# A change to a kernel

A Trainium2 kernel in raw Bass. Each change is traced through the code before it is run; then its result is given, and at the end why.

## The inputs

The reference program's inputs, by name, type and shape:

~~~text
x: float32 [4, 56, 56, 128]
L0_conv_ln1_w: float32 [128]
L0_conv_ln1_b: float32 [128]
L0_conv_w_qkv: float32 [128, 384]
L0_conv_b_qkv: float32 [384]
L0_conv_rpb: float32 [4, 49]
L0_conv_w_proj: float32 [128, 128]
L0_conv_b_proj: float32 [128]
L0_conv_ln2_w: float32 [128]
L0_conv_ln2_b: float32 [128]
L0_conv_w_fc1: float32 [128, 512]
L0_conv_b_fc1: float32 [512]
L0_conv_w_fc2: float32 [512, 128]
L0_conv_b_fc2: float32 [128]
L1_attn_Wq: float32 [128, 128]
L1_attn_bq: float32 [128]
L1_attn_Wk: float32 [128, 128]
L1_attn_bk: float32 [128]
L1_attn_Wv: float32 [128, 128]
L1_attn_bv: float32 [128]
L1_ffn_sigma: float32 [16]
L1_ffn_phi: float32 [4096, 16]
L1_ffn_M_u: float32 [4, 3, 128, 128]
L1_ffn_M_phi_plus: float32 [4, 16, 128, 128]
L1_ffn_M_phi_minus: float32 [4, 16, 128, 128]
L1_ffn_log_weights: float32 [4]
L1_ffn_gumbel: float32 [4]
~~~

## The kernel

This version passes the check below. Parts that the changes do not touch are left out, as marked.

~~~python
import concourse.bass as bass
from concourse import mybir
from concourse.alu_op_type import AluOpType as ALU
from contextlib import ExitStack
import numpy as np
F32 = mybir.dt.float32
BF16 = mybir.dt.bfloat16
I32 = mybir.dt.int32
ACT = mybir.ActivationFunctionType
NB, T, C, NH, HD = 4, 3136, 128, 4, 32
G = 98
NJ = 8
# ... lines 13 to 16 left out
FC, NCH, SLOTS = 28, 28, 784
TERMS = [(0, 0), (0, 1), (1, 0), (0, 2), (1, 1), (2, 0), (1, 2)]
KT = 16 * len(TERMS) + 6
NT = 49
LEAD = 9
# ... lines 22 to 29 left out
        self.buf, self.at = buf, 0
# ... lines 31 to 43 left out
def spread_steps(plan, at, *events):
    plan.setdefault(at, []).extend(events)
def order_ab():
    early, late = {}, {}
    for b in range(NB):
        for J in range(NJ):
# ... lines 50 to 58 left out
            if J == NJ - 1:
# ... lines 60 to 62 left out
                for i in range(NJ):
# ... lines 64 to 66 left out
                    if b == 0 and i % 4 == 3:
                        spread_steps(early, a1 + 4, ("x_again", i // 4))
    p = LEAD + NT * 3 + 1
    spread_steps(late, p, ("p_load", 0))
    spread_steps(late, p + 2, ("p_pick", 0))
    for c in range(5):
        spread_steps(late, p + 4 + 5 * c, ("p_mix", c))
        spread_steps(late, p + 7 + 5 * c, ("p_split", c))
    spread_steps(late, p + 30, ("p_root", 0))
# ... lines 76 to 81 stand in the diff
        n = u - LEAD
        if u == 3:
# ... lines 84 to 87 left out
        for lag, k in ((5, "out"), (4, "keep"), (3, "v_load")):
# ... lines 89 to 110 left out
def last_block(i):
    return min(NJ - 1, (8 * i + 10) // 7)
class Front:
    def __init__(self, nc, ctx, D, S, chains):
        self.D, self.S = D, S
        self.vc, self.gc = chains["dve"], chains["pool"]
        self.order = order_ab()
        self.banks = bank_table(self.order)
        sb = lambda name, shape, dt=F32: ctx.enter_context(nc.sbuf_tensor(name, shape, dt))
        self.psum = D["psum"]
        self.XR = sb("XR", [G, 3 * NJ, 512])
# ... lines 122 to 137 left out
        self.rs = z.part([NB * NJ, 4], G)
        self.nw = [z.part([4, 4], G) for _ in range(8)]
# ... lines 140 to 155 left out
        self.mp, self.mm, self.dif = (A[:, 1024 + 512 * i:1536 + 512 * i] for i in range(3))
        self.mo = [A[:, 2560 + 256 * i:2816 + 256 * i].bitcast(BF16) for i in range(2)]
        self.vp = [A[:, 784 * i:784 * i + 784].bitcast(BF16) for i in range(3)]
        self.vd = K0[0:G, 0:1792].rearrange("p (a x) -> p a x", a=8)
        self.ph = K0[0:G, 1792:2816].rearrange("p (a m k) -> p a m k", a=8, m=4)
# ... lines 161 to 166 stand in the diff
        return self.row(g).rearrange("j (m c) -> j m c", m=4)
    def bank(self, e, k, n, f=0):
# ... lines 169 to 176 left out
    def tensor(self, e):
        S = self.S
        po, pC = self.psum[6], self.psum[7]
        for k, n in self.order:
# ... lines 181 to 198 left out
            elif k == "scores":
                b, i, jx = n // NT, n // 7 % 7, n % 7
                if jx == 0:
                    e.wait_ge(S["spread"], n // 7 + 1)
                    e.wait_ge(S["k"], NJ * b + last_block(i) + 1)
                if n >= 2:
                    e.wait_ge(S["lmax"], n - 1)
# ... lines 206 to 219 left out
            elif k == "out":
# ... lines 221 to 225 left out
                vc, pt = self.VC[n % 4], self.PT[n % 3]
# ... lines 227 to 232 left out
            elif k == "m_proj":
                b, J = n // NJ, n % NJ
# ... lines 235 to 242 left out
            elif k == "m_turn":
                e.wait_ge(S["xnm"], n + 1)
                self.turn_rows(e, self.bank(e, k, n), self.XNm).then_inc(S["tm"], 1)
# ... lines 246 to 259 left out
            elif k == "m_cov":
                b, J = n // NJ, n % NJ
# ... lines 262 to 282 left out
            elif k == "a_apply":
                p = self.bank(e, k, n)
                e.wait_ge(S["xta"], n + 1)
                e.wait_ge(S["kvw"], 2 * (n // NJ) + 2)
                for m in range(4):
# ... lines 288 to 293 stand in the diff
                e.wait_ge(S["d_vd"], 16 * (n + 1))
                for a in range(8):
                    ins = e.matmul(p[:, 0:224], self.ph[:, a, :, :], self.vd[:, a, :], start=a == 0, stop=a == 7)
                ins.then_inc(S["vmul"], 1)
    def scalar(self, e):
        S, col = self.S, self.col
        for k, n in self.order:
# ... lines 301 to 318 left out
            elif k == "q_query":
                b, J = n // NJ, n % NJ
# ... lines 321 to 328 left out
            elif k == "q_key":
                b, J = n // NJ, n % NJ
                if J == 0 and b < 2:
                    e.wait_ge(S["kzero"], b + 1)
                if J == 0 and b >= 2:
                    e.wait_ge(S["scores"], NT * (b - 1))
# ... lines 335 to 375 left out
            elif k == "a_kv":
                e.wait_ge(S["cov"], NJ * n + NJ)
                if n:
                    e.wait_ge(S["addkv"], NJ * n)
                e.activation(self.kv[:, 0, :], self.psum[7][:, 0:128], ACT.Copy)
                e.activation(self.kv[:, 4, 0:1], self.psum[7][:, 128:129], ACT.Copy).then_inc(S["kvc"], 1)
            elif k == "a_turn":
# ... lines 383 to 386 left out
                e.activation(self.XTa[n % 2], p[:, 0:392], ACT.Copy).then_inc(S["xta"], 1)
            elif k == "p_pick":
                e.wait_ge(S["pz"], 1)
                e.activation(self.tm[:, 4:8], self.tm[:, 0:4], ACT.Exp, accum_out=self.tm[:, 17:18]).then_inc(S["pexp"], 1)
            elif k == "p_split":
                for par in range(2 if n < 4 else 1):
                    src, wide = (self.mp, self.dif)[par] if n < 4 else self.mm, 512 if n < 4 else 384
                    for i in range(3):
# ... lines 395 to 397 left out
                        else:
                            e.wait_ge(S["resid"], 2 * (2 * n + par) + i)
                        if t >= 2:
                            e.wait_ge(S[f"d_mo{t % 2}"], 16 * (t // 2))
                        e.activation(self.mo[t % 2][:, 0:wide], src[:, 0:wide], ACT.Copy).then_inc(S["cast"], 1)
            elif k == "p_root":
                for i in range(2):
                    if i == 0:
                        e.wait_ge(S["d_phi"], 16 * 12)
# ... lines 407 to 412 stand in the diff
                    e.wait_ge(S["root"], 2)
                else:
                    e.wait_ge(S["vcut"], n)
                p = self.psum[(0, 1, 5)[self.banks[k, n, 0][0]]]
                e.activation(self.vf, p[:, 0:224], ACT.Copy, scale=self.sg[:, 2:3]).then_inc(S["vf"], 1)
    def moments(self, v, k, g):
        ch, w = self.vc, self.nw[2 * k + g % 2]
        if g >= 2:
            v.wait_ge(self.S[f"rstd{k}"], g - 1)
        for m in range(4):
            ins = v.bn_stats(self.st[:, m, :], self.row(g)[:, 128 * m:128 * m + 128])
        ch.tick(ins)
# ... lines 425 to 433 left out
        v.tensor_scalar(self.rs[:, g, :].bitcast(I32), w[:, 1, :].bitcast(I32), -1, 0x5f3759df,
                        ALU.mult, ALU.add).then_inc(self.S[f"var{k}"], 1)
    def normed(self, v, g, x):
        for m in range(4):
            ins = v.tensor_scalar(x[:, m, 0:128], self.row(g)[:, 128 * m:128 * m + 128],
                                  self.mv[:, g, m, 0:1], self.rs[:, g, m:m + 1], ALU.subtract, ALU.mult)
        return ins
    def vector(self, v):
        S, ch = self.S, self.vc
        for k, n in self.order:
            if k == "setup" and n == 0:
                v.wait_ge(S["one0"], 1)
            elif k == "q_stats":
                if n < 24 and n % NJ == 0:
                    v.wait_ge(S[f"d_x{n // NJ}"], 16)
# ... lines 449 to 451 left out
            elif k == "q_value":
# ... lines 453 to 458 left out
                v.tensor_tensor(self.VS[n % 2].rearrange("j (m c) -> j m c", m=4), p[0:G, :].rearrange("j (m c) -> j m c", m=4),
                                self.rowb[0:G, 0:1, :].broadcast_to([G, 4, 128]), ALU.add).then_inc(S["v"], 1)
            elif k == "smax":
# ... lines 462 to 472 left out
                ins.then_inc(S["lmax"], 1)
# ... lines 474 to 519 left out
            elif k == "a_sum":
# ... lines 521 to 524 left out
                v.tensor_tensor(kv[:, 3, :], kv[:, 3, :], p[:, 0:128], ALU.add).then_inc(S["kvs"], 1)
# ... lines 526 to 532 left out
            elif k == "a_apply":
# ... lines 534 to 536 left out
                v.tensor_tensor(self.row(n), self.row(n), p[0:G, :], ALU.add).then_inc(S["t2"], 1)
                v.wait_ge(S["t2"], n + 1)
                self.moments(v, 3, n)
            elif k == "a_unorm":
# ... lines 541 to 543 left out
                self.normed(v, n, self.XNu[n % 2]).then_inc(S["xnu"], 1)
# ... lines 545 to 548 left out
            elif k == "p_split":
                for par in range(2 if n < 4 else 1):
                    src, wide = (self.mp, self.dif)[par] if n < 4 else self.mm, 512 if n < 4 else 384
                    for i in range(2):
                        t = 3 * (2 * n + par) + i
                        v.wait_ge(S["cast"], t + 1)
                        v.tensor_tensor(src[:, 0:wide], src[:, 0:wide], self.mo[t % 2][:, 0:wide], ALU.subtract).then_inc(S["resid"], 1)
            elif k == "p_root":
                sg = self.sg
                for i in range(2):
# ... lines 559 to 564 left out
                    ch.tick(v.tensor_tensor(sg[:, 3:4], sg[:, 3:4], s, ALU.mult))
                    v.wait_ge(ch.sem, ch.n)
# ... lines 567 to 572 stand in the diff
                    v.wait_ge(S["d_mo0"], 16 * 14)
                    v.wait_ge(S["d_mo1"], 16 * 13)
                v.wait_ge(S["vf"], n + 1)
                ch.tick(v.tensor_copy(self.vp[0][:, cs], self.vf))
                for i in (1, 2):
                    v.wait_ge(ch.sem, ch.n)
                    ch.tick(v.tensor_tensor(self.vf, self.vf, self.vp[i - 1][:, cs], ALU.subtract))
                    v.wait_ge(ch.sem, ch.n)
                    ins = v.tensor_copy(self.vp[i][:, cs], self.vf)
                    if i == 1:
                        ch.tick(ins)
                ins.then_inc(S["vcut"], 1)
    def pick(self, v):
        S, ch, w, lg, tm, mk = self.S, self.vc, self.D["wsel"], self.lg, self.tm, self.mk
        z, y, eq, h = tm[:, 0:4], tm[:, 4:8], tm[:, 8:12], tm[:, 12:16]
        v.wait_ge(S["d_pick"], 48)
        ch.tick(v.tensor_tensor(z, lg[:, 0:4], lg[:, 4:8], ALU.add))
        v.wait_ge(ch.sem, ch.n)
        ch.tick(v.reduce_max(tm[:, 16:17], z, mybir.AxisListType.X))
        v.wait_ge(ch.sem, ch.n)
        v.tensor_scalar(z, z, tm[:, 16:17], None, ALU.subtract).then_inc(S["pz"], 1)
        v.wait_ge(S["pexp"], 1)
        ch.tick(v.reciprocal(tm[:, 18:19], tm[:, 17:18]))
# ... lines 596 to 616 left out
    def mix(self, v, c):
        S, w = self.S, self.D["wsel"]
        for half, dst in enumerate((self.mp, self.mm) if c < 4 else (self.mm,)):
# ... lines 620 to 622 left out
            for i in range(4):
# ... lines 624 to 630 left out
                else:
                    ins = v.scalar_tensor_tensor(dst[:, 0:wide], self.ML[ld % 2][:, 0:wide], w[:, i:i + 1], dst[:, 0:wide],
                                                 ALU.mult, ALU.add)
                ins.then_inc(S["mixed"], 1)
        if c < 4:
            if c:
                v.wait_ge(S["cast"], 6 * c)
            v.wait_ge(S["mixed"], 10 * c + 8)
            v.tensor_tensor(self.dif, self.mp, self.mm, ALU.subtract).then_inc(S["mixed"], 1)
            v.wait_ge(S["mixed"], 10 * c + 9)
            v.tensor_tensor(self.mp, self.mp, self.mm, ALU.add).then_inc(S["mixed"], 1)
    def inverse_root(self, q, k, g):
        ch, w, y = self.gc, self.nw[2 * k + g % 2], self.rs[:, g, :]
        q.wait_ge(self.S[f"var{k}"], g + 1)
        for i in range(3):
            ch.tick(q.tensor_tensor(w[:, 2, :], y, y, ALU.mult))
            q.wait_ge(ch.sem, ch.n)
            ch.tick(q.tensor_tensor(w[:, 2, :], w[:, 2, :], w[:, 0, :], ALU.mult))
            q.wait_ge(ch.sem, ch.n)
            ch.tick(q.tensor_scalar(w[:, 2, :], w[:, 2, :], -0.5, 1.5, ALU.mult, ALU.add))
# ... lines 651 to 655 left out
        if k == 0:
            m_ = self.mv[:, g, :, 0]
            ch.tick(q.tensor_tensor(m_, m_, y, ALU.mult))
            q.wait_ge(ch.sem, ch.n)
            ins = q.tensor_scalar(m_, m_, -1.0, None, ALU.mult)
        ins.then_inc(self.S[f"rstd{k}"], 1)
    def gpsimd(self, q):
        S, ch = self.S, self.gc
        for k, n in self.order:
            if k == "setup" and n == 0:
                q.memset(self.biasN, BIG).then_inc(S["big"], 1)
                q.memset(self.XNc[:, :, 128:129], 1.0).then_inc(S["one0"], 1)
                q.memset(self.SB[0], 0.0).then_inc(S["zero"], 1)
# ... lines 669 to 685 left out
            elif k == "spread":
                b, i = n // 7, n % 7
                q.wait_ge(S["q"], NJ * b + (8 * i + 7) // 7 + 1 if i < 6 else NJ * b + NJ)
# ... lines 689 to 692 left out
                src = self.qT[b % 2].rearrange("c (r w) -> c r w", w=56)[:, 8 * i:8 * i + 8, :].rearrange(
# ... lines 694 to 703 left out
            elif k == "m_proj":
# ... lines 705 to 707 left out
                q.tensor_tensor(self.rows(n), self.rows(n), self.rowb[0:G, 1:2, :].broadcast_to([G, 4, 128]),
                                ALU.add).then_inc(S["addp"], 1)
                self.inverse_root(q, 1, n)
            elif k == "m_norm":
                q.wait_ge(S["xnm"], n + 1)
                q.tensor_tensor(self.rows(n), self.rows(n), self.rowb[0:G, 2:3, :].broadcast_to([G, 4, 128]),
                                ALU.add).then_inc(S["addf"], 1)
# ... lines 715 to 719 left out
            elif k == "a_norm":
                q.wait_ge(S["xna"], n + 1)
                q.wait_ge(S["kvw"], 2 * (n // NJ) + 2)
                q.tensor_tensor(self.rows(n), self.rows(n), self.kv[0:G, 4:5, :].broadcast_to([G, 4, 128]),
                                ALU.add).then_inc(S["addkv"], 1)
            elif k == "a_apply":
                self.inverse_root(q, 3, n)
            elif k == "p_load":
                q.wait_ge(S["scores"], 3 * NT)
                q.memset(self.sg, 1.0)
                q.memset(self.ph, 0.0).then_inc(S["pset"], 1)
# ... lines 731 to 736 stand in the diff
            "(J r) w c -> (J r w c)", r=7).rearrange("(J j x) -> j J x", J=NJ, j=G)[:, J0:J1, :])
    n_rest = 16 * (2 + 4 + 5 + 3 + 3)
    def setup(self, e, part):
        S, D, col = self.S, self.D, self.col
        zero = self.SB[0].rearrange("p a b -> p (a b)")
        biasD = D["biasD"]
        if part == 0:
            self.load_x(e, 0, 0, NJ).then_inc(S["d_x0"], 16)
# ... lines 745 to 751 left out
        elif part == 1:
            e.wait_ge(S["d_big"], 16)
            for h in range(NH):
                for qi in range(8):
                    dst = bass.AP(biasD.tensor, h * 12544 + qi * 1582, [[197, 8], [14, 7], [1, 7]])
                    src = bass.AP(D["rpb"].tensor, h * 49, [[0, 8], [7, 7], [1, 7]])
                    e.dma_start(dst, src).then_inc(S["d_rpb"], 16)
# ... lines 759 to 768 left out
        else:
            self.load_x(e, 1, 0, NJ).then_inc(S["d_x1"], 16)
# ... lines 771 to 781 left out
            self.load_x(e, 2, 0, NJ).then_inc(S["d_x2"], 16)
    def sync(self, e):
        S, D = self.S, self.D
        for k, n in self.order:
            if k == "setup":
                self.setup(e, n)
            elif k == "q_value":
                b, J = n // NJ, n % NJ
# ... lines 790 to 792 left out
            elif k == "v_load":
# ... lines 794 to 800 left out
                if n >= 4:
                    e.wait_ge(S["pv"], n - 3)
                for c in range(2):
                    e.dma_start(self.VC[n % 4][:, c, :], D["Vd"][b, 8 * i + 7 * c:8 * i + 7 * c + 7, 8 * jx:8 * jx + 14, :]
                                ).then_inc(S[f"d_vc{n % 4}"], 16)
# ... lines 806 to 812 stand in the diff
                e.dma_start(D["Un"][b, G * J:G * J + G, :].rearrange("j (m c) -> j m c", m=4),
                            self.XNu[n % 2][:, :, 0:128]).then_inc(S[f"d_un{n % 2}"], 16)
            elif k == "x_again":
                e.wait_ge(S["d_t2a" if n == 0 else "d_t2b"], 64)
                self.load_x(e, 3, 4 * n, 4 * n + 4).then_inc(S[f"d_x{3 + n}"], 16)
            elif k == "p_load":
                e.wait_ge(S["scores"], 3 * NT)
                e.dma_start(self.lg[:, 0:4], row_of(D["log_w"])).then_inc(S["d_pick"], 16)
                e.dma_start(self.lg[:, 4:8], row_of(D["gumbel"])).then_inc(S["d_pick"], 16)
                e.dma_start(self.mk, D["c_msk"].rearrange("(o i) j -> o i j", o=1).broadcast_to([128, 4, 8])).then_inc(S["d_pick"], 16)
                e.wait_ge(S["pset"], 1)
                for q in range(4):
                    e.dma_start(self.sg[32 * q:32 * q + 16, 0:1], col_of(D["sigma"])).then_inc(S["d_phi"], 16)
                phv = D["phi"][0:3136].rearrange("(a j m) k -> j a m k", j=G, m=4)
                for a in range(8):
                    e.dma_start(self.ph[:, a, :, 0:16], phv[:, a]).then_inc(S["d_phi"], 16)
            elif k == "p_mix":
                flat = lambda a: a.rearrange("k d e -> (k d e)").rearrange("(p x) -> p x", p=128)
                for half, M in enumerate((D["M_pp"], D["M_pm"]) if n < 4 else (D["M_u"],)):
                    for i in range(4):
# ... lines 833 to 838 left out
                        src = flat(M[i])[:, 512 * n:512 * n + 512] if n < 4 else flat(M[i])
                        e.dma_start(self.ML[ld % 2][:, 0:512 if n < 4 else 384], src).then_inc(S[f"d_ml{ld % 2}"], 16)
            elif k == "p_split":
                for par in range(2 if n < 4 else 1):
                    for i in range(3):
                        t = 3 * (2 * n + par) + i
                        e.wait_ge(S["cast"], t + 1)
                        if n < 4:
                            dst = D["Mbf"][par, i].rearrange("k x -> (k x)").rearrange("(p x) -> p x", p=128)[:, 512 * n:512 * n + 512]
# ... lines 848 to 853 stand in the diff
                e.dma_start(self.vd, D["c_vdft"][:, :, 224 * n:224 * n + 224]).then_inc(S["d_vd"], 16)
            elif k == "p_store":
                e.wait_ge(S["vcut"], 7)
                for i, (_, v) in enumerate(TERMS):
                    for q in range(4):
                        e.dma_start(D["VbD"][q % 2, 16 * i:16 * i + 16, :, 56 * (q // 2):56 * (q // 2) + 56],
                                    self.vp[v][32 * q:32 * q + 16, :].rearrange("k (c x) -> k c x", c=NCH)).then_inc(S["d_vb"], 16)
FRONT_SIGNALS = ("""
    big one0 zero kzero qbias bias spread scores lmax prob pn turn keep pv orow
    tq xnq xtq qmm q kmm k vmm v proj x1 addp xnm addf tm xtm fc1 hid fc2 x2 xnc cov
    kvc kv1 kvmm kvb kv2 kvsum kvs kvw xna ta xta app addkv t2 xnu
# ... lines 865 to 871 stand in the diff
        self.D, self.S, self.f = D, S, front
        XR, W = front.XR, front.W
        self.psum = D["psum"]
        self.F = XR[:, 8:24, :].rearrange("p a b -> p (a b)")[:, 0:6272].rearrange("p (c a x) -> p c a x", c=2, a=4)
        self.U = [v.rearrange("d (s m r) -> d s m r", m=4, r=2)
                  for v in (front.kP[1].rearrange("p a b -> p (a b)")[:, 0:3136], front.qT[1][:, :])]
        w = Carver(W)
        self.UA, self.UR, self.EV, self.OD = ([w.part([4, 256], G) for _ in range(2)] for _ in range(4))
        self.rev = D["rev"]
    def slot(self, i):
        return self.psum[(2, 3, 4, 6)[i % 4]]
    def wait_slot(self, e, i):
        if i >= 4:
            w, r = (i - 4) // 10, (i - 4) % 10
            if r < 2:
# ... lines 887 to 954 stand in the diff
        self.D, self.S, self.gc = D, S, chains["pool"]
        sb = lambda name, shape, dt=F32: ctx.enter_context(nc.sbuf_tensor(name, shape, dt))
        self.psum = D["psum"]
        self.M = D["zone"][:, :].bitcast(BF16)[0:KT].rearrange("p (a d e) -> p a e d", a=2, e=128)
        self.Gm = sb("Gm", [128, 2, 112, 128])
        self.V = [sb(f"V{i}", [KT, 2, 112], BF16) for i in range(2)]
        self.TW = [sb(f"TW{i}", [128, 3, FC]) for i in range(2)]
        self.UL = sb("UL", [128, NB, FC, 8])
# ... lines 963 to 967 left out
    def order():
        out = [("load", 0, 0)] + [("filter", 0, i) for i in range(32)]
        for s in range(2 * NCH):
            ch, par = s // 2, s % 2
# ... lines 972 to 989 left out
    def tensor(self, e):
        S = self.S
        e.wait_ge(S["zb"], 1)
        for k, s, i in self.order():
            ch, par = s // 2, s % 2
            if k == "filter":
                t = 32 * s + i
                if i == 0:
                    if s == 0:
                        e.wait_ge(S["d_m"], 16 * 18)
# ... lines 1000 to 1028 left out
    def evict_filter(self, e, s, i):
        src = self.psum[(32 * s + i) % 4].rearrange("d (e x) -> d x e", x=128)[:, 0:112, :]
# ... lines 1031 to 1036 left out
        ch = s // 2
# ... lines 1038 to 1043 left out
    def scalar(self, e):
        S = self.S
        for k, s, i in self.order():
            if k == "filter" and i % 2 == 0:
                dst, src = self.evict_filter(e, s, i)
                e.activation(dst, src, ACT.Copy).then_inc(S["gm_act"], 1)
            elif k == "sums" and s % 2 and i in (7, 13):
                dst, src = self.evict_sums(e, s, i // 4)
                e.activation(dst, src, ACT.Copy).then_inc(S["ys_act"], 1)
    def vector(self, v):
        S = self.S
        for k, s, i in self.order():
            if k == "filter" and i % 2:
                dst, src = self.evict_filter(v, s, i)
                v.tensor_copy(dst, src).then_inc(S["gm_dve"], 1)
            elif k == "sums" and s % 2 and i in (3, 11):
                dst, src = self.evict_sums(v, s, i // 4)
                v.tensor_copy(dst, src).then_inc(S["ys_dve"], 1)
    def gpsimd(self, q):
        S, ch = self.S, self.gc
        q.memset(self.zb[:, :], 0.0).then_inc(S["zb"], 1)
        for k, c, _ in self.order():
            if k != "load":
                continue
            u, u7, w, tmp = self.UL, self.U7[c % 2], self.TW[c % 2], self.tmp
# ... lines 1069 to 1093 left out
    def sync(self, e):
        S, D = self.S, self.D
        for k, c, _ in self.order():
            if k == "load":
                if c >= 2:
                    e.wait_ge(S["gmm"], 64 * (c - 1))
                    e.wait_ge(S["u7"], c - 1)
                e.dma_start(self.V[c % 2][:, :, :], D["VbD"][:, :, c, :].rearrange("a k x -> k a x")).then_inc(S[f"d_v{c % 2}"], 16)
                e.dma_start(self.TW[c % 2][:, :, :], D["c_tw"][:, FC * c:FC * c + FC].rearrange("(o a) s -> o a s", o=1
                            ).broadcast_to([128, 3, FC])).then_inc(S[f"d_tw{c % 2}"], 16)
                if c:
                    e.wait_ge(S["u7"], c)
                e.dma_start(self.UL.rearrange("d b s x -> d b (s x)"), D["Ud"][:, :, FC * 8 * c:FC * 8 * c + FC * 8]
                            ).then_inc(S["d_ul"], 16)
            elif k == "store":
                e.wait_ge(S["ys_act"], 2 * c + 2)
                e.wait_ge(S["ys_dve"], 2 * c + 2)
                for x in range(4):
                    e.dma_start(D["Yd"][FC * c:FC * c + FC].rearrange("(g s) r x -> s r g x", s=4)[x],
                                self.YS[32 * x:32 * x + 32, :, :]).then_inc(S["d_y"], 16)
            elif k == "ahead":
                e.wait_ge(S["gmm"], 64 * NCH)
                e.wait_ge(S["d_y"], 64 * (NCH - 1))
                for a in range(7):
                    load_y(e, D, D["YL0"], a, 0, 0).then_inc(S["d_yl0"], 16)
            elif k == "inverse":
                e.dma_start(D["IV"], D["c_inv"]).then_inc(S["d_iv"], 16)
        e.wait_ge(S["d_y"], 64 * NCH)
        load_y(e, D, D["YL0"], 7, 0, 0).then_inc(S["d_yl0"], 16)
FILTER_SIGNALS = "zb gmm gm_act gm_dve u7 sums ys_act ys_dve d_m d_v0 d_v1 d_tw0 d_tw1 d_ul d_y d_yl0 d_yl1 d_iv".split()
def load_y(e, D, yl, a, b, pp):
    src = D["Yd"][G * a:G * a + G].rearrange("s (p r b) x -> s b p r x", r=2, b=4)[:, b, 2 * pp:2 * pp + 2]
    return e.dma_start(yl[:, a], src)
class Inverse:
    def __init__(self, nc, ctx, D, S):
        self.D, self.S = D, S
# ... lines 1130 to 1137 left out
    def rows(self, A, n, k):
        b, pp = n // 2, n % 2
        return A[b, 392 * k:392 * k + 392, 256 * pp:256 * pp + 256].rearrange("(a p) x -> p a x", p=G)
# ... lines 1141 to 1150 left out
    def tensor(self, e):
        S, D = self.S, self.D
        e.wait_ge(S["d_iv"], 16)
        for t in range(33):
            n, jt = t // 4, t % 4
            if t < 32:
                i = self.bank("sum", t)
                self.wait_bank(e, i)
                p = self.psum[i % 8]
                for c in range(2):
                    for a in range(8):
                        if a in (0, 4) and c == 0 and jt == 0:
                            e.wait_ge(S["yc"], 2 * n + a // 4 + 1)
                        k = (a >= 4) ^ c
                        ins = e.matmul(p[0:G, 256 * c:256 * c + 256], D["IV"][:, c, a, G * jt:G * jt + G],
                                       self.YC[n % 2][:, int(k), a], start=a == 0, stop=a == 7)
                ins.then_inc(S["idft"], 1)
            if t:
                i = self.bank("turn", t - 1)
                self.wait_bank(e, i)
                e.wait_ge(S["tdif"], t)
                e.matmul(self.psum[i % 8][0:G, 0:256], D["rev"][:, :], self.TT[(t - 1) % 2][:, 1], start=True, stop=True
                         ).then_inc(S["tmm"], 1)
    def scalar(self, e):
        S = self.S
        for t in range(32):
            e.wait_ge(S["idft"], t + 1)
            if t >= 2:
                e.wait_ge(S["tsum"], t - 1)
            e.activation(self.S2[t % 2][:, :], self.psum[self.bank("sum", t) % 8][0:G, 256:512], ACT.Copy).then_inc(S["half"], 1)
    def combine(self, v, n, part):
        S, h, k = self.S, part // 2, part % 2
# ... lines 1183 to 1188 left out
        ins = v.tensor_tensor(yc[:, k, hs], yl[:, hs, :, 0, q:q + 128], yl[:, hs, :, 1, 128 - q:256 - q], op)
# ... lines 1190 to 1195 left out
    def vector(self, v):
        S, w = self.S, self.D["wsel"]
        for part in range(4):
            self.combine(v, 0, part)
        for t in range(33):
            n, jt = t // 4, t % 4
            if t < 32:
                p, tt = self.psum[self.bank("sum", t) % 8], self.TT[t % 2]
                v.wait_ge(S["half"], t + 1)
                if t >= 2:
                    v.wait_ge(S["tmm"], t - 1)
                v.tensor_tensor(tt[:, 1], p[0:G, 0:256], self.S2[t % 2][:, :], ALU.subtract).then_inc(S["tdif"], 1)
                v.tensor_tensor(tt[:, 0], p[0:G, 0:256], self.S2[t % 2][:, :], ALU.add).then_inc(S["tsum"], 1)
            if t:
                m, jm = (t - 1) // 4, (t - 1) % 4
                rn = self.RN[m % 2]
                v.wait_ge(S["tmm"], t)
                v.scalar_tensor_tensor(rn[:, 1, 3 - jm], self.psum[self.bank("turn", t - 1) % 8][0:G, 0:256],
                                       w[0:G, 15 - jm:16 - jm], rn[:, 1, 3 - jm], ALU.mult, ALU.add).then_inc(S["turned"], 1)
            if t < 32:
                rn = self.RN[n % 2]
                if jt == 0:
                    v.wait_ge(S[f"d_rn{n % 2}"], 32 * (n // 2 + 1))
                v.wait_ge(S["tsum"], t + 1)
                v.scalar_tensor_tensor(rn[:, 0, jt], tt[:, 0], w[0:G, 8 + jt:9 + jt], rn[:, 0, jt], ALU.mult, ALU.add).then_inc(S["kept"], 1)
                if n + 1 < 8:
                    self.combine(v, n + 1, jt)
    def sync(self, e):
        S, D = self.S, self.D
        for a in range(8):
            load_y(e, D, self.YL[1], a, 0, 1).then_inc(S["d_yl1"], 16)
        for k in range(2):
            e.dma_start(self.RN[0][:, k], self.rows(D["T2"], 0, k)).then_inc(S["d_rn0"], 16)
        for n in range(8):
            if n + 2 < 8:
                e.wait_ge(S["yc"], 2 * n + 2)
                for a in range(8):
                    load_y(e, D, self.YL[n % 2], a, (n + 2) // 2, n % 2).then_inc(S[f"d_yl{n % 2}"], 16)
            if n + 1 < 8:
                if n >= 1:
                    e.wait_ge(S[f"d_o{(n + 1) % 2}"], 32 * ((n - 1) // 2 + 1))
                for k in range(2):
                    e.dma_start(self.RN[(n + 1) % 2][:, k], self.rows(D["T2"], n + 1, k)).then_inc(S[f"d_rn{(n + 1) % 2}"], 16)
            e.wait_ge(S["turned"], 4 * n + 4)
            e.wait_ge(S["kept"], 4 * n + 4)
            for k in range(2):
                e.dma_start(self.rows(self.out, n, k), self.RN[n % 2][:, k]).then_inc(S[f"d_o{n % 2}"], 16)
# ... lines 1243 to 1260 stand in the diff
        banks = ctx.enter_context(nc.psum_tensor("banks", [128, 8 * 512], F32))
        zone = ctx.enter_context(nc.sbuf_tensor("zone", [128, 16384], F32))
        D = dict(x=x, ln1_w=ln1_w, ln1_b=ln1_b, w_qkv=w_qkv, b_qkv=b_qkv, rpb=rpb, w_proj=w_proj, b_proj=b_proj,
                 ln2_w=ln2_w, ln2_b=ln2_b, w_fc1=w_fc1, b_fc1=b_fc1, w_fc2=w_fc2, b_fc2=b_fc2,
                 Wq=Wq, bq=bq, Wk=Wk, bk=bk, Wv=Wv, bv=bv, sigma=sigma, phi=phi, M_u=M_u, M_pp=M_pp, M_pm=M_pm,
                 log_w=log_w, gumbel=gumbel, c_id=c_id, c_fwd=c_fwd, c_vdft=c_vdft, c_tw=c_tw, c_inv=c_inv,
                 c_ar=c_ar, c_msk=c_msk, c_rev=c_rev, out=out, zone=zone,
                 Vd=dr("Vd", [NB, PW, PW, C]), biasD=dr("biasD", [NH, 64, 196]), T2=dr("T2", [NB, SLOTS, 512]),
                 Un=dr("Un", [NB, SLOTS, 512]), Ud=dr("Ud", [128, NB, SLOTS * 8]), Yd=dr("Yd", [SLOTS, 32, 256]),
                 Mbf=dr("Mbf", [2, 3, 16, 16384], BF16), MUd=dr("MUd", [3, 3, 16384], BF16),
                 VbD=dr("VbD", [2, KT, NCH, 112], BF16), psum=[banks[:, 512 * i:512 * i + 512] for i in range(8)],
                 wsel=ctx.enter_context(nc.sbuf_tensor("wsel", [128, 24], F32)),
                 rev=ctx.enter_context(nc.sbuf_tensor("rev", [G, G], F32)),
                 IV=zone[0:G, 8192:14464].rearrange("p (c a x) -> p c a x", c=2, a=8),
                 YL0=zone[0:G, 0:8192].rearrange("p (a q r x) -> p a q r x", a=8, q=2, r=2))
# ... lines 1276 to 1313 stand in the diff
        with ExitStack() as c2:
            filters = Filters(nc, c2, D, S, chains)
            filters.tensor(pe)
            filters.scalar(act)
            filters.vector(dve)
            filters.gpsimd(pool)
            filters.sync(sp)
            for e in (pe, act, dve, pool):
                e.drain().then_inc(S["filter_end"], 1)
            for e in (pe, act, dve, pool, sp):
                e.wait_ge(S["filter_end"], 4)
# ... lines 1325 to 1331 left out
def tables():
    NP_, J = 1568, 784
    even = np.arange(0, 784, 2)
    odd = np.arange(1, 784, 2)
    slots = np.concatenate([even, odd])
    j = np.arange(392)[:, None] + 0.5
    th = lambda a, f: 2 * np.pi * a * f / NP_
    fe, fo = even[None, :].astype(float), odd[None, :].astype(float)
    fi = fe.copy()
    fi[0, 0] = 784.0
    Fe = np.concatenate([np.cos(th(j, fe)), -np.sin(th(j, fo))], 1)
    Fo = np.concatenate([np.cos(th(j, fo)), -np.sin(th(j, fi))], 1)
    fwd = np.stack([Fe, Fo], 0).reshape(2, 4, 98, 784).transpose(2, 0, 1, 3)
    jj = np.arange(784)[:, None].astype(float)
    fs = slots[None, :].astype(float)
    V = np.empty((784, 784, 2))
    V[:, :, 0] = np.cos(th(jj, fs))
    V[:, :, 1] = -np.sin(th(jj, fs))
    V[:, 0, 1] = np.cos(th(jj[:, 0], 784.0))
    vdft = V.reshape(8, 98, 1568).transpose(1, 0, 2)
    tc, ts = np.cos(th(1.0, slots)), np.sin(th(1.0, slots))
    tci = tc.copy()
    tci[0] = -1.0
    tw = np.stack([tc, ts, tci])
    w = np.full(784, 2.0)
    w[0] = 1.0
    jr = np.arange(392)[None, :] + 0.5
    ev, od = slots[:392, None].astype(float), slots[392:, None].astype(float)
    wc = w[:392, None] / NP_
    evi = ev.copy()
    evi[0, 0] = 784.0
    C1 = np.concatenate([wc * np.cos(th(jr, ev)), -2.0 / NP_ * np.sin(th(jr, od))])
    C2 = np.concatenate([-wc * np.sin(th(jr, evi)), 2.0 / NP_ * np.cos(th(jr, od))])
    inv = np.stack([C1, C2], 0).reshape(2, 8, 98, 392).transpose(2, 0, 1, 3)
    f = lambda a: np.ascontiguousarray(a, dtype=np.float32)
    return f(fwd), f(vdft), f(tw), f(inv)
# ... lines 1368 to 1394 left out
~~~

## The check

Each version is built for the chip and then run in the instruction-level simulator with its race detector on. The run must end, and the outputs must be finite and agree with the reference within bounds. A version can fail by a data race, a semaphore race, a deadlock, NaN or inf, wrong values, a read of memory that it has not written, or a refusal by the build. The simulator fills memory that was never written with NaN and refuses most reads of bytes that still belong to an earlier tile.

## Change 1, to the kernel above

~~~diff
--- before.py
+++ after.py
@@ -76,6 +76,18 @@
     for c in range(7):
         spread_steps(late, p + 32 + 3 * c, ("p_vdft", c))
     spread_steps(late, p + 54, ("p_store", 0))
+    f = LEAD + NT * 4 + 13
+    spread_steps(late, f - 1, ("f_tables", 0), ("f_load", 0), ("f_load", 1))
+    jobs = [(w, i) for w in range(2 * NB) for i in range(10)]
+    for at, (w, i) in enumerate(jobs):
+        u = f + 5 + at // 5 if w < 6 else f + 20 + at // 5
+        if i == 0 and 0 < w < 7:
+            spread_steps(late, u if w < 5 else f + 20, ("f_load", w + 1))
+        if w == 6 and i == 0:
+            spread_steps(late, f + 20, ("w_load", 0))
+        spread_steps(late, u, ("f_turn", 2 * w + i) if i < 2 else ("f_dft", 8 * w + i - 2))
+        if w % 2 and i in (5, 9):
+            spread_steps(late, u, ("f_store", w - 1 + (i == 9)))
     last = max(max(early), max(late))
     order = [("setup", 0)]
     for u in range(last + 1):
@@ -161,6 +173,7 @@
         self.vf = K0[:, 2816:3040]
         self.lg, self.tm, self.sg = K0[:, 3040:3048], K0[:, 3080:3104], K0[:, 3104:3108]
         self.mk = K0[:, 3048:3080].rearrange("p (i j) -> p i j", i=4)
+        self.spec = Spectrum(D, S, self)
     def row(self, g):
         return self.XR[:, g % (3 * NJ), :]
     def rows(self, g):
@@ -288,6 +301,8 @@
                     ins = e.matmul(p[0:G, 128 * m:128 * m + 128], self.XTa[n % 2][:, G * m:G * m + G], self.kv[:, 2, :],
                                    start=True, stop=True)
                 ins.then_inc(S["app"], 1)
+            elif k in ("f_turn", "f_dft"):
+                self.spec.tensor(e, k, n)
             elif k == "p_vdft":
                 p = self.bank(e, k, n)
                 e.wait_ge(S["d_phi"], 16 * 12)
@@ -407,6 +422,8 @@
                     else:
                         e.wait_ge(S["root"], 1)
                     e.activation(self.sg[:, i + 1:i + 2], self.sg[:, i:i + 1], ACT.Sqrt).then_inc(S["sqrt"], 1)
+            elif k == "f_dft":
+                self.spec.scalar(e, k, n)
             elif k == "p_vdft":
                 e.wait_ge(S["vmul"], n + 1)
                 if n == 0:
@@ -567,6 +584,8 @@
                     ch.tick(v.tensor_tensor(r, r, sg[:, 3:4], ALU.add))
                     v.wait_ge(ch.sem, ch.n)
                     v.tensor_scalar(r, r, 0.5, None, ALU.mult).then_inc(S["root"], 1)
+            elif k == "f_turn":
+                self.spec.vector(v, k, n)
             elif k == "p_vdft":
                 cs = slice(224 * n, 224 * n + 224)
                 if n == 0:
@@ -731,6 +750,17 @@
             elif k == "p_store":
                 for par in range(2):
                     q.dma_start(self.D["VbD"][par, 112:118], self.D["c_ar"][par]).then_inc(S["d_ar"], 16)
+    def load_weights(self, e):
+        S, D = self.S, self.D
+        M = D["zone"][:, :].bitcast(BF16).rearrange("p (a x) -> p a x", a=2)
+        e.wait_ge(S["xnu"], NB * NJ)
+        e.wait_ge(S["d_mo0"], 16 * 14)
+        e.wait_ge(S["d_mo1"], 16 * 13)
+        for par in range(2):
+            for k, (m, _) in enumerate(TERMS):
+                e.dma_start(M[16 * k:16 * k + 16, par, :], D["Mbf"][par, m]).then_inc(S["d_m"], 16)
+            for r, tap in ((112, par), (115, 2)):
+                e.dma_start(M[r:r + 3, par, :], D["MUd"][:, tap, :]).then_inc(S["d_m"], 16)
     def load_x(self, e, b, J0, J1):
         s0 = NJ * (b % 3)
         return e.dma_start(self.XR[:, s0 + J0:s0 + J1, :], self.D["x"][b].rearrange(
@@ -806,7 +836,7 @@
             elif k == "a_apply":
                 b, J = n // NJ, n % NJ
                 e.wait_ge(S["t2"], n + 1)
-                e.dma_start(D["T2"][b, G * J:G * J + G, :], self.row(n)).then_inc(S["d_t2a" if n < 4 else "d_t2b" if n < 8 else "d_t2"], 16)
+                e.dma_start(D["T2"][b, G * J:G * J + G, :], self.row(n)).then_inc(S["d_t2a" if n < 4 else "d_t2b" if n < 8 else "d_t2" if n < 24 else "d_t2c"], 16)
             elif k == "a_unorm":
                 b, J = n // NJ, n % NJ
                 e.wait_ge(S["xnu"], n + 1)
@@ -848,6 +878,10 @@
                         else:
                             dst = D["MUd"][i].rearrange("k x -> (k x)").rearrange("(p x) -> p x", p=128)
                         e.dma_start(dst, self.mo[t % 2][:, 0:512 if n < 4 else 384]).then_inc(S[f"d_mo{t % 2}"], 16)
+            elif k in ("f_tables", "f_load", "f_store"):
+                self.spec.sync(e, k, n)
+            elif k == "w_load":
+                self.load_weights(e)
             elif k == "p_vdft":
                 if n:
                     e.wait_ge(S["vmul"], n)
@@ -865,7 +899,7 @@
     var0 var1 var2 var3 rstd0 rstd1 rstd2 rstd3
     pset pz pexp mixed cast resid sqrt root vmul vf vcut
     d_x0 d_x1 d_x2 d_x3 d_x4 d_first d_bv d_big d_rpb d_zero d_bias d_rest d_vs0 d_vs1 d_vc0 d_vc1 d_vc2 d_vc3
-    d_t2 d_t2a d_t2b d_un0 d_un1 d_pick d_phi d_ml0 d_ml1 d_mo0 d_mo1 d_vd d_vb d_ar
+    d_t2 d_t2a d_t2b d_t2c d_un0 d_un1 d_pick d_phi d_ml0 d_ml1 d_mo0 d_mo1 d_vd d_vb d_ar
 """).split()
 class Spectrum:
     def __init__(self, D, S, front):
@@ -887,68 +921,82 @@
                 e.wait_ge(self.S["evod"], 2 * w + r + 1)
             else:
                 e.wait_ge(self.S["fu"], 8 * w + r - 1)
-    def tensor(self, e, jobs):
+    def tensor(self, e, k, n):
         S = self.S
-        for w in jobs:
-            if w == 0:
+        if k == "f_turn":
+            w, a = n // 2, n % 2
+            if n == 0:
                 e.wait_ge(S["d_fwd"], 32)
-            e.wait_ge(S[f"d_u{w % 2}"], 32 * (w // 2 + 1))
-            for a in (0, 2):
-                i = 10 * w + a // 2
-                self.wait_slot(e, i)
-                p = self.slot(i)
-                for k in range(2):
-                    ins = e.matmul(p[0:G, 256 * k:256 * k + 256], self.rev[:, :], self.UR[w % 2][:, 3 - a - k, :], start=True, stop=True)
-                ins.then_inc(S["revmm"], 1)
-            e.wait_ge(S["evod"], 2 * w + 2)
-            for j in range(8):
-                blk, m, c = j // 4, j // 2 % 2, j % 2
-                half, src = c ^ blk, (self.EV, self.OD)[c][w % 2]
-                self.wait_slot(e, 10 * w + 2 + j)
-                p = self.slot(10 * w + 2 + j)
-                for a in range(4):
-                    ins = e.matmul(p[:, 0:392], src[:, a, 128 * m:128 * m + 128],
-                                   self.F[:, c, a, 392 * half:392 * half + 392], start=a == 0, stop=a == 3)
-                ins.then_inc(S["dft"], 1)
-    def scalar(self, e, jobs):
+                e.wait_ge(S["lmax"], NB * NT)
+                e.wait_ge(S["keep"], NB * NT)
+                e.wait_ge(S["orow"], 7 * NB)
+            if a == 0:
+                e.wait_ge(S[f"d_u{w % 2}"], 32 * (w // 2 + 1))
+            self.wait_slot(e, 10 * w + a)
+            p = self.slot(10 * w + a)
+            for x in range(2):
+                ins = e.matmul(p[0:G, 256 * x:256 * x + 256], self.rev[:, :], self.UR[w % 2][:, 3 - 2 * a - x, :], start=True, stop=True)
+            ins.then_inc(S["revmm"], 1)
+        elif k == "f_dft":
+            w, j = n // 8, n % 8
+            blk, m, c = j // 4, j // 2 % 2, j % 2
+            half, src = c ^ blk, (self.EV, self.OD)[c][w % 2]
+            if j == 0:
+                e.wait_ge(S["evod"], 2 * w + 2)
+            self.wait_slot(e, 10 * w + 2 + j)
+            p = self.slot(10 * w + 2 + j)
+            for a in range(4):
+                ins = e.matmul(p[:, 0:392], src[:, a, 128 * m:128 * m + 128], self.F[:, c, a, 392 * half:392 * half + 392],
+                               start=a == 0, stop=a == 3)
+            ins.then_inc(S["dft"], 1)
+    def scalar(self, e, k, n):
         S = self.S
-        for w in jobs:
-            mp = w % 2
-            for j in range(8):
-                blk, m, c = j // 4, j // 2 % 2, j % 2
-                if mp == 0 and j % 4 == 0 and w >= 2:
-                    e.wait_ge(S[f"d_ud{blk}"], 16 * (w // 2))
-                e.wait_ge(S["dft"], 8 * w + j + 1)
-                e.activation(self.U[blk][:, :, 2 * mp + m, c ^ blk], self.slot(10 * w + 2 + j)[:, 0:392], ACT.Copy).then_inc(S["fu"], 1)
-    def vector(self, v, jobs):
+        if k == "f_dft":
+            w, j = n // 8, n % 8
+            blk, m, c = j // 4, j // 2 % 2, j % 2
+            if w % 2 == 0 and j % 4 == 0 and w >= 2:
+                e.wait_ge(S[f"d_ud{blk}"], 16 * (w // 2))
+            e.wait_ge(S["dft"], n + 1)
+            e.activation(self.U[blk][:, :, 2 * (w % 2) + m, c ^ blk], self.slot(10 * w + 2 + j)[:, 0:392], ACT.Copy).then_inc(S["fu"], 1)
+    def vector(self, v, k, n):
         S = self.S
-        for w in jobs:
-            v.wait_ge(S[f"d_u{w % 2}"], 32 * (w // 2 + 1))
-            if w >= 2:
-                v.wait_ge(S["dft"], 8 * (w - 1))
-            for a in (0, 2):
-                v.wait_ge(S["revmm"], 2 * w + a // 2 + 1)
-                pv = self.slot(10 * w + a // 2)[0:G, :].rearrange("p (a x) -> p a x", a=2)
-                v.tensor_tensor(self.EV[w % 2][:, a:a + 2, :], self.UA[w % 2][:, a:a + 2, :], pv, ALU.add)
-                v.tensor_tensor(self.OD[w % 2][:, a:a + 2, :], self.UA[w % 2][:, a:a + 2, :], pv, ALU.subtract).then_inc(S["evod"], 1)
-    def tables(self, e):
+        if k == "f_turn":
+            w, a = n // 2, n % 2
+            if a == 0:
+                v.wait_ge(S[f"d_u{w % 2}"], 32 * (w // 2 + 1))
+                if w >= 2:
+                    v.wait_ge(S["dft"], 8 * (w - 1))
+            v.wait_ge(S["revmm"], n + 1)
+            pv = self.slot(10 * w + a)[0:G, :].rearrange("p (a x) -> p a x", a=2)
+            v.tensor_tensor(self.EV[w % 2][:, 2 * a:2 * a + 2, :], self.UA[w % 2][:, 2 * a:2 * a + 2, :], pv, ALU.add)
+            v.tensor_tensor(self.OD[w % 2][:, 2 * a:2 * a + 2, :], self.UA[w % 2][:, 2 * a:2 * a + 2, :], pv, ALU.subtract
+                            ).then_inc(S["evod"], 1)
+    def sync(self, e, k, n):
         S, D = self.S, self.D
-        e.wait_ge(S["d_t2"], 16 * 24)
-        e.dma_start(self.rev[:, :], D["c_rev"]).then_inc(S["d_fwd"], 16)
-        e.dma_start(self.F, D["c_fwd"]).then_inc(S["d_fwd"], 16)
-    def load(self, e, w):
-        b, mp = w // 2, w % 2
-        rows = lambda k: self.D["Un"][b, 392 * k:392 * k + 392, 256 * mp:256 * mp + 256].rearrange("(a p) x -> p a x", p=G)
-        if w >= 2:
-            e.wait_ge(self.S["evod"], 2 * (w - 2) + 2)
-        e.dma_start(self.UA[w % 2], rows(0)).then_inc(self.S[f"d_u{w % 2}"], 16)
-        e.dma_start(self.UR[w % 2], rows(1)).then_inc(self.S[f"d_u{w % 2}"], 16)
-    def store(self, e, w):
-        b = w // 2
-        for blk in range(2):
-            e.wait_ge(self.S["fu"], 8 * w + 4 * blk + 4)
-            e.dma_start(self.D["Ud"][:, b, 3136 * blk:3136 * blk + 3136], self.U[blk].rearrange("d s m r -> d (s m r)")
-                        ).then_inc(self.S[f"d_ud{blk}"], 16)
+        if k == "f_tables":
+            e.wait_ge(S["d_t2"], 16 * 16)
+            e.wait_ge(S["xnu"], 24)
+            e.dma_start(self.rev[:, :], D["c_rev"]).then_inc(S["d_fwd"], 16)
+            e.dma_start(self.F, D["c_fwd"]).then_inc(S["d_fwd"], 16)
+        elif k == "f_load":
+            b, mp = n // 2, n % 2
+            rows = lambda x: D["Un"][b, 392 * x:392 * x + 392, 256 * mp:256 * mp + 256].rearrange("(a p) x -> p a x", p=G)
+            if n == 0:
+                e.wait_ge(S["pv"], NB * NT)
+                e.wait_ge(S["d_un0"], 16 * 12)
+                e.wait_ge(S["d_un1"], 16 * 12)
+            if n == 6:
+                e.wait_ge(S["d_un0"], 16 * 16)
+                e.wait_ge(S["d_un1"], 16 * 16)
+            if n >= 2:
+                e.wait_ge(S["evod"], 2 * (n - 2) + 2)
+            e.dma_start(self.UA[n % 2], rows(0)).then_inc(S[f"d_u{n % 2}"], 16)
+            e.dma_start(self.UR[n % 2], rows(1)).then_inc(S[f"d_u{n % 2}"], 16)
+        elif k == "f_store":
+            b, blk = n // 2, n % 2
+            e.wait_ge(S["fu"], 16 * b + 8 + 4 * blk + 4)
+            e.dma_start(D["Ud"][:, b, 3136 * blk:3136 * blk + 3136], self.U[blk].rearrange("d s m r -> d (s m r)")
+                        ).then_inc(S[f"d_ud{blk}"], 16)
 SPECTRUM_SIGNALS = "d_fwd d_u0 d_u1 d_ud0 d_ud1 revmm evod dft fu".split()
 class Filters:
     def __init__(self, nc, ctx, D, S, chains):
@@ -1243,18 +1291,11 @@
         e.wait_ge(S["d_o0"], 32 * 4)
         e.wait_ge(S["d_o1"], 32 * 4)
 INVERSE_SIGNALS = "ycs yc idft half tdif tsum tmm turned kept d_rn0 d_rn1 d_o0 d_o1".split()
-def load_m(e, D, S):
-    M = D["zone"][:, :].bitcast(BF16).rearrange("p (a x) -> p a x", a=2)
-    for par in range(2):
-        for k, (m, _) in enumerate(TERMS):
-            e.dma_start(M[16 * k:16 * k + 16, par, :], D["Mbf"][par, m]).then_inc(S["d_m"], 16)
-        for r, tap in ((112, par), (115, 2)):
-            e.dma_start(M[r:r + 3, par, :], D["MUd"][:, tap, :]).then_inc(S["d_m"], 16)
 def program(nc, x, ln1_w, ln1_b, w_qkv, b_qkv, rpb, w_proj, b_proj, ln2_w, ln2_b, w_fc1, b_fc1, w_fc2, b_fc2,
             Wq, bq, Wk, bk, Wv, bv, sigma, phi, M_u, M_pp, M_pm, log_w, gumbel,
             c_id, c_fwd, c_vdft, c_tw, c_inv, c_ar, c_msk, c_rev, out):
     with ExitStack() as ctx:
-        names = FRONT_SIGNALS + SPECTRUM_SIGNALS + FILTER_SIGNALS + INVERSE_SIGNALS + ["front_end", "filter_end"]
+        names = FRONT_SIGNALS + SPECTRUM_SIGNALS + FILTER_SIGNALS + INVERSE_SIGNALS + ["filter_end"]
         S = {n: ctx.enter_context(nc.semaphore(n)) for n in names}
         chains = {n: Chain(ctx.enter_context(nc.semaphore(f"chain_{n}"))) for n in ("dve", "pool")}
         dr = lambda name, shape, dt=F32: nc.dram_tensor(name, shape, dt, kind="Internal").ap()
@@ -1276,38 +1317,11 @@
         pe, act, dve, pool, sp = nc.tensor, nc.scalar, nc.vector, nc.gpsimd, nc.sync
         with ExitStack() as c2:
             front = Front(nc, c2, D, S, chains)
-            spec = Spectrum(D, S, front)
             front.tensor(pe)
             front.scalar(act)
             front.vector(dve)
             front.gpsimd(pool)
             front.sync(sp)
-            for e in (pe, act, dve, pool):
-                e.drain().then_inc(S["front_end"], 1)
-            for e in (pe, act, dve, pool, sp):
-                e.wait_ge(S["front_end"], 4)
-            spec.tensor(pe, range(8))
-            spec.scalar(act, range(8))
-            spec.vector(dve, range(8))
-            sp.wait_ge(S["d_un0"], 16 * 16)
-            sp.wait_ge(S["d_un1"], 16 * 16)
-            sp.wait_ge(S["d_t2a"], 64)
-            sp.wait_ge(S["d_t2b"], 64)
-            spec.tables(sp)
-            spec.load(sp, 0)
-            spec.load(sp, 1)
-            sp.wait_ge(S["d_mo0"], 16 * 14)
-            sp.wait_ge(S["d_mo1"], 16 * 13)
-            load_m(sp, D, S)
-            for w in range(8):
-                if w % 2:
-                    spec.store(sp, w)
-                if w + 2 < 8:
-                    spec.load(sp, w + 2)
-            sp.wait_ge(S["d_ud0"], 64)
-            sp.wait_ge(S["d_ud1"], 64)
-            sp.wait_ge(S["d_vb"], 16 * 28)
-            sp.wait_ge(S["d_ar"], 32)
             for e in (pe, act, dve, pool):
                 e.wait_ge(S["d_ud0"], 64)
                 e.wait_ge(S["d_ud1"], 64)
~~~

### Trace

1. Hunks, in order.
- `order_ab`: adds `f_tables`, `f_load`, `f_turn`, `f_dft`, `f_store` and `w_load` from step f-1.
- `Front.__init__`: builds `Spectrum` inside the front.
- `tensor`, `scalar`, `vector`: dispatch the `f_*` events (PSUM banks 2, 3, 4, 6; semaphores `revmm`, `evod`, `dft`, `fu`).
- `load_weights`: writes `zone` from `Mbf` and `MUd`, counting `d_m`.
- `sync`: T2 stores with n >= 24 count on `d_t2c`; SP dispatches `f_tables`, `f_load`, `f_store`, `w_load`.
- Signals: `d_t2c` added, `front_end` removed.
- `Spectrum`: methods go per event, with new waits in front of the loads and the first turn.
- `program`: drops the `front_end` barrier and SP's waits on `d_un0`, `d_un1`, `d_t2a`, `d_t2b`, `d_mo0`, `d_mo1`, `d_ud0`, `d_ud1`, `d_vb` and `d_ar`. The waits of `pe, act, dve, pool` on `d_ud0` and `d_ud1` stay.

2. Schedule. f = 9 + 196 + 13 = 218. `f_tables` and loads 0 and 1 fall at 217. Window w=0 fills steps 223 and 224, w=5 fills 233 and 234, w=6 starts at 238 + 12 = 250, and w=7 ends at 253. `("f_load", w + 1)` runs for w=1..6, so loads 2..7 each occur once. Loads 6 and 7 and `w_load` fall at 238. `p_store` is at 157 + 54 = 211.

3. Can the new events deadlock?
- Load 2 waits `evod` >= 2, which window 0's two turns give at 223; load 2 is at 225.
- Load 7 waits `evod` >= 12, given by window 5's turns at 233, before 238.
- `f_store` 0 (w=1, i=5) waits `fu` >= 12. Job i=5 is dft 11, which gives 12. `f_store` 7 (w=7, i=9) waits 48+8+4+4 = 64, and dft 63 gives 64.
- ScalarE at w=2, j=0 waits `d_ud0` >= 16, from store 0 issued in window 1. At w=6 it waits 48, from stores 0, 2 and 4.

These close. Load 6 and `w_load` at 238 need all 32 `a_unorm` events ahead of them on SP. The `early` placements of batch 3 are left out, so this cannot be settled from the print; no printed line shows a cycle.

4. Does `self.F` overwrite live rows? It covers 6272 floats of XR from slot 8, so slots 8 to 20. `row(g)` uses g % 24, so these are g = 8..20; batch 3 (g = 24..31) sits in slots 0..7. The T2 stores n = 8..23 are sixteen on `d_t2`, and `e.wait_ge(S["d_t2"], 16 * 16)` is their full total, since n >= 24 was moved off that name. `e.wait_ge(S["xnu"], 24)` covers the last normalisation read, which follows the `t2` add and the moments of each row. Closed.

5. Are `U` and the banks free? `U[0]` is `kP[1]` and `U[1]` is `qT[1]`, which batch 3 also uses (3 % 2 = 1). PE waits `lmax` >= 196 before turn 0, and lmax 196 follows the last scores, which themselves wait on `spread` >= 28. ScalarE writes `U` only after `dft`, hence after that. Banks 2, 3, 4 and 6 are guarded by `lmax`, `keep` and `orow` at their totals; `bank_table` is left out, though `(0, 1, 5)[self.banks[k, n, 0][0]]` shows the vdft work on other banks. No fault appears in the print. The carving of `W` is left out; `pv` >= 196 at load 0 and the `lmax`/`keep` waits guard it as far as shown.

6. Does `Un` land before its reads? Windows 0..5 are batches 0..2: 24 stores split over two counters, 12 each, and load 0 waits 16*12 on both. Could a batch 3 store fill that count early? Each `a_unorm` store alternates on `n % 2`, and with stores in flight on one counter the Trainium skill's DMA page warns that a later DMA's early increments can fill a count. The guards of `XNu` reuse are in left-out lines, so this stays open as a possible fault. Load 6 waits 16*16, the full total, so batch 3 is covered.

7. `load_weights` waits `d_mo0` at 16*14 and `d_mo1` at 16*13. There are 4*2*3 + 3 = 27 cast pieces, t = 0..26, 14 even and 13 odd, so `Mbf` and `MUd` have landed. PE waits `d_m` 16*18, and 2*(7+2) = 18 DMAs supply it. `xnu` >= 32 precedes the write of `zone`. Those lines close as printed.

8. What replaces SP's removed waits? After `front.sync(sp)` the program has only `for e in (pe, act, dve, pool):` with the `d_ud0` and `d_ud1` waits, then the `Filters` block. The hunk header counts 11 new lines, all printed, and the filters block follows, so no hidden line lies between. SP is not in that tuple.

9. SP's first filter work is `("load", 0, 0)`. With c = 0, both `if c >= 2` and `if c` are false, so SP issues without any wait:
- `V[0]` from `D["VbD"][:, :, 0, :]`;
- `TW[0]`;
- `UL` from `D["Ud"][:, :, 0:224]`, all four batches.

10. Who writes those `Ud` bytes? `f_store` 6 writes `D["Ud"][:, 3, 0:3136]` and counts `d_ud0`, and columns 0..223 lie inside that range. SP issues store 6, waits `fu` >= 64 for store 7, issues it, and goes straight to the load. `fu` 64 is ScalarE's progress and says nothing of store 6 landing. Does the shared SP queue order the write before the read? The Trainium skill's page on DMA bandwidth and descriptors says it does not: two DMAs on one engine or queue are unordered for a read of what the first wrote, and the issuer must wait on the first one's completion semaphore. The waits of the other four engines do not order SP, because no SP wait stands between. This is a write and a read of the same DRAM bytes with no ordering, on every schedule.

11. `VbD` is alike. `p_store` issues 28 DMAs on `d_vb`, and the pool queue issues two more for rows 112..117 on `d_ar`. The removed `sp.wait_ge(S["d_vb"], 16 * 28)` and `sp.wait_ge(S["d_ar"], 32)` have no replacement in the diff. The left-out SP lines are in `q_value`, `v_load` (last at about step 201) and `p_mix` (177), all before step 211. So the load of `V[0]` also reads unordered bytes. In time these stores were probably long finished, but no SP wait is on `d_vb` or `d_ar`.

12. `d_t2c` is incremented by eight stores, and no added or printed line waits on it. Those stores read XR slots 0..7, memory that is released before `Filters` allocates, and they write the T2 rows of batch 3 that `Inverse` reads. Lines 1325 to 1331 are left out, so the T2 read stays open. Where `Gm` or `V` reuse XR's bytes, the reuse has no printed wait on `d_t2c`; exact placement is not shown.

13. Weighing. The window arithmetic and the F overlay hold. The certain fault is the first filter load on SP: it reads `VbD` and then `Ud` while their writers are awaited by no semaphore on SP. A race detector should flag this before any values are compared. The step 3 hang remains possible only through unseen placements. The forecast is a data race.

Verdict before the run: it fails with a data race (chance of passing: 4 in 100).

### Result

The version failed with a data race.

~~~text
RaceCondition: Single-core race (core 0)
READ(VbD) without proper synchronization with prior op WRITE(VbD) that updates d_ar to 16, but this READ only waited on d_ar >= 0. Both are SDMA packets (numbered per (queue, engine) ring, over the whole run, in the order their producers registered them): prior is packets on SWDGE queue 0 (qPoolDynamic) engines 0,1,2,3,4,5,6,7,8,9,10,11,12,13,14,15 (#0 on engine 0); current is packets on HWDGE queue of SP (qSPDynamicHW) engines 0,1 (#724 on engine 0): different DMA queues, and nothing but a waited semaphore orders packets across queues. Remedy: wait the earlier DMA's semaphore before issuing t [cut]
Prior Instruction I-18399 :  PL DMACopy out=[dt.bfloat16@VbD_set+351232:[[1176, 16], [1, 1176]]] in=[dt.float32@in_c_ar_dram_set:[[1176, 16], [1, 1176]]] queue=qPoolDynamic mode=Copy oob_is_err=True cce_op=AluOpType.bypass single_packet=False ant_dge_precooked=False  update:S[d_ar]+=16
Current Instruction I-37305 :  SP DMACopy out=[dt.bfloat16@V0_set:[[224, 118], [112, 2], [1, 112]]] in=[dt.bfloat16@VbD_set:[[3136, 118], [370048, 2], [1, 112]]] queue=qSPDynamicHW mode=Copy oob_is_err=True cce_op=AluOpType.bypass single_packet=False ant_dge_precooked=True  update:S[d_v0]+=16
~~~

## Trying a fix

Steps 8 to 11 found this: current `I-37305` is SP's load of `V[0]`, the prior write `I-18399` is Pool's on `d_ar`, and SP waited only `d_ar >= 0`. Unawaited `d_vb`, `d_ud0`, `d_ud1` and step 12's `d_t2c` are the same slip. The message's remedy is cut.

~~~diff
--- before.py
+++ after.py
@@ -1323,5 +1323,8 @@
             front.gpsimd(pool)
             front.sync(sp)
-            for e in (pe, act, dve, pool):
+            sp.wait_ge(S["d_vb"], 16 * 28)
+            sp.wait_ge(S["d_ar"], 32)
+            for e in (pe, act, dve, pool, sp):
+                e.wait_ge(S["d_t2c"], 16 * 8)
                 e.wait_ge(S["d_ud0"], 64)
                 e.wait_ge(S["d_ud1"], 64)
~~~

SP now awaits 28 stores on `d_vb`, two on `d_ar`, and four on each of `d_ud0` and `d_ud1` before its first filter load. All five engines await the eight stores on `d_t2c`. Every count is its printed total, and all writers are issued earlier, so no cycle arises. The main risk is a reuse of the front's memory that the removed `front_end` barrier ordered and that left-out placements hide. A pass is likely. Chance of passing: 83 in 100.

The patched version passed the check.

The run confirms that the reported race is gone and that the waits added for `d_vb`, `d_ar`, `d_ud0`, `d_ud1` and `d_t2c` pass; the patched version was not run on a chip. The patch cures the fault and keeps the merged schedule. Only SP issues the filter loads; the `d_t2c` waits of the other four engines may be more order than needed. They give up little filter work of those engines, which await the later `d_ud0` and `d_ud1` stores anyway.

## Why change 1 failed

The rule that decides the case is in the message and in the Trainium skill's page on DMA bandwidth and descriptors: issue order does not put one DMA's write before another's read; a waited completion semaphore does.

Before the change, SP's `sp.wait_ge(S["d_ar"], 32)`, in the block that change 1 deletes, protected this load.

A chip has no guarantee either. The store is issued far earlier, at step 211 against the end of the schedule at 253, so stale bytes are possible, though likely rare (not run).

The trace in hindsight. The trace's forecast of a data race was right. Step 11 holds the reported pair; steps 8 and 9 supply the missing SP wait and the unguarded load.

Step 11 is false in "`p_mix` (177)": the last is 157 + 4 + 20 = 181, still before 211. Its "last at about step 201" for `v_load` subtracts the lag. An `out` at lag 5 must follow its `v_load` at lag 3, so the lags are delays and the last `v_load` falls at 9 + 195 + 3 = 207, also before 211. Its list of left-out SP lines omits `setup`, which also has some, all earlier.

Step 10's `Ud` pair and step 11's `d_vb` pair share SP's queue; the message reports neither, and the patched version waits for both. It also supplies the `d_t2c` wait that step 12 found missing.

The failing run itself settles step 3's hang: the reported read stands behind SP's last `f_store`, which waits `fu` >= 64, so SP had got past its `f_*` events and `w_load`. The patched version leaves that schedule as it was and ran to the end. Steps 5, 6 and 12 rested partly on left-out lines.

To carry over. When a barrier block between two phases is dissolved, list each deleted wait and the engine that held it, then find which wait, on that engine or passed on to it through another engine's semaphore, now stands before the next phase's first DMA. Issue order alone does not make DRAM bytes written by an earlier DMA safe for a later DMA to read, whether the two share a queue or not; such a wait does.
